# A change to a kernel

A Trainium2 kernel in raw Bass. Each change is traced through the code before it is run; then its result is given, and at the end why.

## The inputs

From the reference program:

~~~python
kernel_name = 'mk_hybrid_d1_jaxref_r4_f88e99'
~~~

The reference program's inputs, by name, type and shape:

~~~text
L0_attn_a_x: float32 [8, 1024, 256]
L0_attn_a_ln_w: float32 [256]
L0_attn_a_ln_b: float32 [256]
L0_attn_a_Wq: float32 [256, 256]
L0_attn_a_Wk: float32 [256, 256]
L0_attn_a_Wv: float32 [256, 512]
L0_attn_a_Wg: float32 [256, 512]
L0_attn_a_g_norm_w: float32 [128]
L0_attn_a_Wo: float32 [512, 256]
L0_attn_b_wq: float32 [256, 256]
L0_attn_b_bq: float32 [256]
L0_attn_b_wk: float32 [256, 256]
L0_attn_b_bk: float32 [256]
L0_attn_b_wv: float32 [256, 256]
L0_attn_b_bv: float32 [256]
L0_attn_b_wo: float32 [256, 256]
L0_attn_b_bo: float32 [256]
L0_attn_b_rel_bias: float32 [32, 16]
L0_ffn_W_r: float32 [256, 256]
L0_ffn_W_k: float32 [256, 256]
L0_ffn_W_v: float32 [256, 256]
L0_ffn_mu_r: float32 [256]
L0_ffn_mu_k: float32 [256]
~~~

## The kernel

This version passes the check below. Parts that the changes do not touch are left out, as marked.

~~~python
from contextlib import ExitStack
import concourse.bass as bass
from concourse import mybir
F32 = mybir.dt.float32
F32R = mybir.dt.float32r
ALU = mybir.AluOpType
ACT = mybir.ActivationFunctionType
AX_X = mybir.AxisListType.X
P = 128
EPS = 1e-5
RET_HEADS = 4
HEADS = 16
BUCKETS = 32
PARTS = 2
HALF = 64
RUNS = ((0, 0, 2), (32, 1, 1))
FIXED = 32
BIAS_ROW = 48
MAX_ROW = 63
COLS = (1, 3, 0, 2)
RING = 12
LAG = 2
AHEAD = 22
SLOTS = 2
KEY_ORDER = ((0, 4, 1, 5, 2, 6, 3, 7), (3, 0, 4, 1, 5, 2, 6, 7))
class Tally:
    def __init__(self, sem, each, step=1):
        self.sem, self.each, self.step = sem, each, step
    def at(self, b, n):
        return (b + 1) * (self.each * self.step) + n * self.step
def band(half, j):
    lo, hi = P * j - 512 * half, P * j + 2 * P - 512 * half
    a, z = max(lo, 0), min(hi, 512)
    return (a, z, a - lo) if a < z else None
def build(nc, ins, out):
    x, ln_w, ln_b, Wq, Wk, Wv, Wg, g_norm_w, Wo = ins[:9]
    wq, bq, wk, bk, wv, bv, wo, bo, rel_bias, W_r, W_k, W_v, mu_r, mu_k = ins[9:23]
    c_ident, c_cos, c_sin, c_decay, c_mask, c_gamma, c_onehot, c_rows = ins[23:]
    B, T, D = x.shape
    NT = T // P
    NG = NT // 4
    C = D // P
    DK, DV = D // RET_HEADS, 2 * D // RET_HEADS
    HD = D // HEADS
    NU = HEADS * NT
    NS = HEADS // 4 * 2 * NT
    with ExitStack() as ctx:
        def sb(name, shape, dt=F32):
            return ctx.enter_context(nc.sbuf_tensor(name, shape, dt))
        def sem(name):
            return ctx.enter_context(nc.semaphore(name))
        tallies = {"pe": [], "act": [], "dve": [], "pool": [], "sp": []}
        def tally(owner, name, each, step=1):
            t = Tally(sem(name), each, step)
            tallies[owner].append(t)
            return t
        def count(name):
            return sem(name)
        psum = ctx.enter_context(nc.psum_tensor("psum", [P, 8, 512], F32))
        bank = [psum[:, i, :] for i in range(8)]
        ident = sb("ident", [P, P])
        cos = sb("cos", [P, NT, DK])
        sin = sb("sin", [P, NT, DK])
# ... lines 64 to 68 left out
        WT = sb("WT", [P, 7, C, D])
        W_R, W_K, W_V, A_Q, A_K, A_V, A_O = range(7)
        vec = sb("vec", [P, 24])
        LN_W, LN_B, BQ, BK, BV, MU_R, MU_K, GW, NU_R, NU_K = [slice(2 * i, 2 * i + 2) for i in range(10)]
# ... lines 73 to 76 left out
        SQ = sb("SQ", [P, HEADS // 2, T], F32R)
        SK = sb("SK", [P, HEADS // 2, T], F32R)
# ... lines 79 to 90 left out
        S = sb("S", [P, 2, DV])
# ... lines 92 to 108 left out
        Z = sb("Z", [P, 7680])
        def cut(at, n):
            return Z[:, at:at + n]
        qkr = cut(0, 1024).rearrange("p (a n) -> p a n", a=2)
        kT = cut(1024, 512).rearrange("p (a c n) -> p a c n", a=2, c=2)
        AT = cut(1536, 512)
        zn = cut(2048, 512).rearrange("p (a n) -> p a n", a=2)
        zT = cut(2560, 512).rearrange("p (a c n) -> p a c n", a=2, c=C)
        ra = cut(3072, 512)
        rb = cut(3584, 512)
# ... lines 119 to 129 left out
        scratch = nc.dram_tensor("bias_scratch", (HEADS, 384), F32, kind="Internal").ap()
        rows_scratch = nc.dram_tensor("bias_rows", (P, HEADS * 384), F32, kind="Internal").ap()
        parts_scratch = nc.dram_tensor("parts", (2, HEADS, PARTS, HD, T), F32, kind="Internal").ap()
# ... lines 133 to 161 left out
        z_tp = tally("pe", "z_tp", NT)
        z_T = tally("act", "z_T", 2 * NT)
        p_qk = tally("pe", "p_qk", NT)
        p_v = tally("pe", "p_v", NT)
        p_g = tally("pe", "p_g", NT)
        rope_ab = tally("dve", "rope_ab", 3 * NT)
        rope_sum = tally("pool", "rope_sum", NT)
        rope_qk = tally("pool", "rope_qk", NT)
        qk_tp = tally("pe", "qk_tp", NT)
        kq_T = tally("act", "kq_T", 3 * NT)
        att = tally("pe", "att", NT)
# ... lines 173 to 175 left out
        p_st = tally("pe", "p_st", NT - 1)
        s_upd = tally("dve", "s_upd", 2 * (NT - 1))
        o_sq = tally("act", "o_sq", 4 * NT)
        o_arg = tally("pool", "o_arg", NT)
# ... lines 180 to 229 left out
        w_tp = tally("pe", "w_tp", 4)
        w_T_early = tally("dve", "w_T_early", 2)
        w_T = tally("act", "w_T", 2)
        p_wo = tally("pe", "p_wo", 4)
        x_att = tally("dve", "x_att", 4)
        def prime(eng, owner):
            for t in tallies[owner]:
                eng.sem_inc(t.sem, t.each * t.step)
        def need(eng, t, b, n):
            eng.wait_ge(t.sem, t.at(b, n))
        def reach(eng, done, n):
            if n > 0:
                eng.wait_ge(done, n)
        def norm_at(b, n):
            if n < 4:
                return 4 * b + 2 * max(b - 1, 0) + n
            return 4 * min(b + 2, B) + 2 * b + n - 4
        def mix_at(b, q):
            if q < 2:
                return 2 * b + 2 * max(b - 1, 0) + q
            return 2 * min(b + 2, B) + 2 * b + q - 2
        def stand_alone(eng):
            eng.nop(nofuse=True)
        bands = [band((s // 8) % 2, KEY_ORDER[(s // 8) % 2][s % 8]) for s in range(NS)]
        banded = [sum(z is not None for z in bands[:s + 1]) for s in range(NS)]
        units = [min(NU, AHEAD + 2 * (s + 1)) for s in range(NS)]
        def unit(u):
            blk, ii, hh = u // 16, u % 16 // 4, u % 4
            return blk // 2 * 4 + hh, blk % 2 * 4 + ii, blk, hh * 4 + ii
        def qk_order(n):
            return n // 4, n // 2 % 2, n % 2
        def step(s):
            hg, half = s // 16, s // 8 % 2
            return hg, half, KEY_ORDER[half][s % 8]
        ROWS_END = units.index(NU) + 1
        W_IN = (0, 2, 2, 6)
        W_OUT = (1, 0, 3, 7)
        LN_BANK = (0, 0, 0, 0, 4, 4)
        K_BANK = (2, 2, 6, 6)
        def row_bank(c):
            return bank[c % 3]
        def col_bank(n):
            return bank[3 + n % 3]
        def sum_bank(k):
            return bank[6 + k % 2]
        def rows_of(h, n=HALF):
            return slice(HALF * (h % 2), HALF * (h % 2) + n)
        def block_before(s):
            return (s + 3) // 8 if (s + 3) % 8 == 0 and 0 < (s + 3) // 8 < 8 else None
        def output_before(s):
            return (s - 11) // 8 if s >= 11 and (s - 11) % 8 == 0 else None
        SHARES = (slice(0, 4), slice(4, 8), slice(8, 16))
        N_TABLES, N_RAW, N_CONST = 6, 7, 19
        def max_rows_in(eng, blk):
            h0, q0 = blk // 2 * 4, blk % 2 * 512
            for hh in range(4):
                r = HALF * (hh % 2) + MAX_ROW
                eng.dma_start(SQ_words[r:r + 1, (h0 + hh) // 2, q0:q0 + 512],
                              mrow[4 * hh:4 * hh + 4, blk % 2, :].bitcast(F32)).then_inc(mx_in[blk % 2].sem, 16)
        block = ctx.enter_context(nc.Block())
        @block.sync
        def _(sp):
            prime(sp, "sp")
            xv = x.rearrange("b (t p) d -> b p t d", p=P)
            ov = out.rearrange("b (t p) d -> b p t d", p=P)
            for b in range(2):
                sp.dma_start(X_of[b], xv[b]).then_inc(x_in[b], 16)
            def load(dst, src, done):
                sp.dma_start(dst, src, allow_slow_non_contiguous=True).then_inc(done, 16)
            load(ident[:, :], c_ident, s_tables)
            load(xkT[0:BUCKETS, 0, 0:384], c_onehot, s_tables)
            load(xkT[0:BUCKETS, 1, 0:HEADS], rel_bias, s_tables)
            load(xkT[0:HEADS, 1, 32:64], rel_bias.rearrange("k h -> h k"), s_tables)
            load(xrT[:, 0, :], bass.AP(rel_bias.tensor, 0, [[0, P], [1, BUCKETS * HEADS]]), s_tables)
            load(xrT[:, 1, 0:64], c_rows, s_tables)
            for i, w in enumerate((W_r, W_k, W_v, wq, wk, wv, wo)):
                load(raw[:, i], w.rearrange("(c p) n -> p c n", p=P), s_raw)
            vectors = ((LN_W, ln_w), (LN_B, ln_b), (BQ, bq), (BK, bk), (BV, bv), (MU_R, mu_r), (MU_K, mu_k))
            for at, v in vectors:
# ... lines 309 to 331 left out
            def spread_directly(b, s):
                need(sp, c_lo, b, 3 + s)
                stack = (SQ_words, SK_words)[s]
                for h in range(4):
                    for group, part in enumerate(((1, 0, 0), (0, 1, 0))[s]):
                        r0 = HALF * (h % 2) + HD * group
                        sp.dma_start(stack[r0:r0 + HD, h // 2, :],
                                     split[0][s][HD * h:HD * h + HD, part, :].bitcast(F32))\
                            .then_inc(spread_first[s].sem, 16)
            def parts_store(b, h, s):
                need(sp, c_lo, b, 4 * h + 3 + s)
                p0 = (64, 0)[h]
                done = (first_out, parts_out)[h][s]
                for part in range(PARTS):
                    slot = (1 - part, part)[s]
                    sp.dma_start(parts_scratch[s, (4, 8)[h]:8 * h + 8, slot],
                                 split[h][s][p0:P, part, :].bitcast(F32)).then_inc(done.sem, 16)
            def spread_rows(b, share, s):
                heads = SHARES[share]
                need(sp, (first_out, parts_out)[share - 1][s], b, 2)
                stack = (SQ_words, SK_words)[s]
                for row, q_slot, length in RUNS:
                    slot = (q_slot, 0)[s]
                    for half in range(2):
                        r0 = HALF * half + row
                        sp.dma_start(stack[r0:r0 + HD * length, heads.start // 2:heads.stop // 2, :],
                                     parts_scratch[s, heads.start + half:heads.stop:2, slot:slot + length]
                                     .rearrange("h k d n -> (k d) h n")).then_inc(spread[share].sem, 16)
            def store(b):
                for g in range(NG):
                    reach(sp, x_ffn, 2 * mix_at(b, 2 + g) + 2)
                    sp.dma_start(ov[b, :, 4 * g:4 * g + 4], X_of[b % 2][:, 4 * g:4 * g + 4, :]).then_inc(stored[g].sem, 16)
# ... lines 364 to 380 left out
                    if blk == 4 and 0 < b < B - 1:
                        for g in range(NG):
                            need(sp, stored[g], b - 1, 1)
                        sp.dma_start(X_of[(b + 1) % 2], xv[b + 1]).then_inc(x_in[(b + 1) % 2], 16)
            store(B - 1)
            for g in range(NG):
                need(sp, stored[g], B - 1, 1)
            for i in range(2):
                sp.wait_ge(x_in[i], 16 * (B // 2))
        @block.tensor
        def _(pe):
            prime(pe, "pe")
            pe.wait_ge(s_tables, 16 * N_TABLES)
            pe.matmul(bank[7][0:HEADS, 0:384], xkT[0:BUCKETS, 1, 0:HEADS], xkT[0:BUCKETS, 0, 0:384],
                      start=True, stop=True).then_inc(s_dist, 1)
            pe.wait_ge(s_raw, 16 * N_RAW)
            for w in range(7):
                for ci in range(C):
                    for co in range(C):
                        mm = pe.transpose(bank[w][:, ci * D + co * P:ci * D + co * P + P],
                                          raw[:, w, co, ci * P:ci * P + P], ident[:, :])
                mm.then_inc(s_wt, 1)
            pe.wait_ge(s_wts, 7)
            pe.wait_ge(s_bvb, 2)
            for c in range(C):
                mm = pe.matmul(bank[0][:, 0:D], nrm[:, 0, c * P:c * P + P], WT[:, A_O, c, :],
                               start=c == 0, stop=c == C - 1)
            mm.then_inc(s_bvo, 1)
            pe.wait_ge(s_cbias, 1)
            pe.wait_ge(s_exp, 1)
            pe.wait_ge(s_bank6, 1)
            pe.wait_ge(s_zero, 6)
            pe.wait_ge(s_rowq, HEADS)
            pe.wait_ge(s_rowsk, 32)
            def z_transposes(b, t):
                need(pe, z_norm, b, t + 1)
                if t == 0:
                    need(pe, x_att, b - 1, 2)
                else:
                    need(pe, s_upd, b, 2 * (t - 1))
                    need(pe, z_T, b, 2 * t)
                    need(pe, w_T, b - 1, 2)
                for c in range(C):
                    mm = pe.transpose(bank[6 if t else 0][:, c * P:c * P + P], zn[:, t % 2, c * P:c * P + P], ident[:, :])
                mm.then_inc(z_tp.sem, 1)
            def project(b, t, dst, c0, done):
                for c in range(C):
                    mm = pe.matmul(bank[dst], zT[:, t % 2, c, :], Wqkvg[:, c, c0:c0 + 512],
                                   start=c == 0, stop=c == C - 1)
                mm.then_inc(done.sem, 1)
            def ln_transposes(b, n):
                at = norm_at(b, n)
                reach(pe, fn_norm, 4 * at + 4)
                reach(pe, fn_T, 2 * at)
                if n == 4 and b < B - 1:
                    need(pe, vx_cp, b + 1, 2)
                if n == 4 and b == B - 1:
                    need(pe, e_p, b, 4 * NS)
                if n == 5:
                    reach(pe, r_tanh, 2 * mix_at(b, 2) + 2)
                for c in range(C):
                    for i in range(4):
                        mm = pe.transpose(bank[LN_BANK[n] + c][:, i * P:i * P + P], nrm[:, i, c * P:c * P + P],
                                          ident[:, :])
                    mm.then_inc(fn_tp, 1)
            def mix_k(b, q, o):
                at = mix_at(b, q)
                if q < 2:
                    reach(pe, k_relu, 2 * at + o - 1)
                elif q == 2:
                    reach(pe, kv_r, 2 * mix_at(min(b + 1, B - 1), 1) + o + 1)
                    if b == B - 1:
                        need(pe, x_att, b, 4)
                else:
                    reach(pe, kv_r, 2 * mix_at(b, 2) + o + 1)
                for c in range(C):
                    if o == 0:
                        reach(pe, mix_b, 4 * at + c + 1)
                    mm = pe.matmul(bank[K_BANK[q] + o], WT[:, W_K, c, o * P:o * P + P], xkT[:, c, :],
                                   start=c == 0, stop=c == C - 1)
                mm.then_inc(p_k, 1)
            def mix_r(b, q, pr):
                at = mix_at(b, q)
# ... lines 464 to 469 left out
                if q == 2:
                    need(pe, vx_cp, min(b + 1, B - 1), 4)
                    reach(pe, fn_T, 2 * norm_at(b, 4) + 2)
                if q == 3:
# ... lines 474 to 493 left out
            def channel_mix(b):
                mix_kv(b, 0, 0)
                ln_transposes(b, 1)
                mix_kv(b, 0, 1)
                for o in range(2):
                    mix_k(b, 1, o)
                for pr in range(2):
                    mix_r(b, 1, pr)
                for pr in range(2):
                    mix_kv(b, 1, pr)
            def last_mix_and_rows(b):
                rows = 0
                def some_rows(n):
                    nonlocal rows
                    for u in range(rows, rows + n):
                        score_rows(b, u, 0)
                        score_rows(b, u, 1)
                    rows += n
# ... lines 512 to 551 left out
            def qk_project(b, n):
                h, g, side = qk_order(n)
                need(pe, c_lo, b, n - 1)
                for c in range(C):
                    mm = pe.matmul(bank[2 + n % 2], WT[:, A_Q + side, c, h * P:h * P + P],
                                   nT[:, c, 1 + 512 * g:513 + 512 * g], start=c == 0, stop=c == C - 1)
                mm.then_inc(p_qkT.sem, 1)
            def v_project(b, pr):
                need(pe, vx_cp, b, pr - 1)
                if pr >= 2 and b > 0:
                    reach(pe, fn_T, 2 * norm_at(b - 1, 4) + 2)
                for i in range(2):
                    t = 2 * pr + i
                    for c in range(C):
                        mm = pe.matmul(bank[4 + pr % 2][:, i * D:i * D + D], nT[:, c, 1 + t * P:1 + t * P + P],
                                       WT[:, A_V, c, :], start=c == 0, stop=c == C - 1)
                mm.then_inc(p_vx.sem, 1)
            def rows_wait(b, u):
                if u == 0:
                    need(pe, spread_first[0], b, 12)
                    need(pe, spread_first[1], b, 12)
                for share in (1, 2):
                    if u == NT * SHARES[share].start:
                        need(pe, spread[share], b, 8)
# ... lines 576 to 589 left out
            def max_transpose(b, blk):
                need(pe, mx_f, b, blk + 1)
                if blk < 2:
                    reach(pe, kv_r, 2 * (mix_at(b - 1, 3) if b > 0 else mix_at(b, 1)) + 2)
                else:
                    need(pe, o_n, b, blk - 1)
                pe.transpose(sum_bank(blk)[0:16, 0:P], mx[:, blk, :], ident[:, :]).then_inc(mx_tp.sem, 1)
            def score_cols(b, s, i):
                hg, half, j = step(s)
# ... lines 599 to 601 left out
                if n < 3:
                    need(pe, vx_cp, b, 4)
                    if b > 0:
                        reach(pe, r_tanh, 2 * mix_at(b - 1, 3) + 2)
                else:
                    need(pe, e_p, b, n - 2)
                h = 4 * hg + COLS[i]
# ... lines 609 to 611 left out
            def output_copied(b, k):
                if k == 6:
                    need(pe, o_cp_6, b, 1)
                else:
                    need(pe, o_cp, b, k + 1 if k < 6 else 7)
            def weigh(b, s, part):
                hg, half, j = step(s)
                if part == 0:
                    if bands[s]:
                        need(pe, e_band, b, 4 * banded[s])
                    else:
                        need(pe, e_p, b, 4 * s + 4)
                    if s % 8 == 0:
# ... lines 625 to 632 left out
            def output_transposes(b, k):
                output_copied(b, k)
                for i in range(4):
                    mm = pe.transpose(sum_bank(k)[:, i * P:i * P + P], oT[:, i * P:i * P + P], ident[:, :])
                mm.then_inc(o_tp.sem, 1)
            def w_transposes(b, pr):
                need(pe, o_n, b, 7 + pr // 2)
                if pr == 0:
                    need(pe, mx_r, b, 2 * NU)
                elif pr == 2:
                    need(pe, x_att, b, 2)
                for i in range(2):
                    for c in range(C):
                        mm = pe.transpose(bank[W_IN[pr]][:, (2 * i + c) * P:(2 * i + c) * P + P],
                                          aO[:, 2 * pr + i, c * P:c * P + P], ident[:, :])
                mm.then_inc(w_tp.sem, 1)
            def w_project(b, pr):
                need(pe, *((w_T_early, b, pr + 1) if pr < 2 else (w_T, b, pr - 1)))
                if pr == 2:
                    need(pe, e_p, b, 4 * NS)
                for i in range(2):
                    for c in range(C):
                        mm = pe.matmul(bank[W_OUT[pr]][:, i * D:i * D + D],
                                       aT[:, pr % 2, (2 * i + c) * P:(2 * i + c) * P + P],
                                       WT[:, A_O, c, :], start=c == 0, stop=c == C - 1)
                mm.then_inc(p_wo.sem, 1)
            def y_transposes(b, u):
                need(pe, y_h, b, 4 * u + 4)
                need(pe, x1, b, u)
                if u == 0:
                    need(pe, x_att, b - 1, 4)
                for i in range(4):
                    mm = pe.transpose(bank[7][:, i * P:i * P + P], y[:, i * P:i * P + P], ident[:, :])
                mm.then_inc(y_tp.sem, 1)
            def y_project(b, u):
                need(pe, y_T, b, u + 1)
                for h in range(RET_HEADS):
                    mm = pe.matmul(bank[7][:, 0:D], yT[:, h * P:h * P + P], WoS[:, h, :],
                                   start=h == 0, stop=h == 3)
                mm.then_inc(p_w.sem, 1)
            def first_projects(b):
                need(pe, z_T, b, 2)
                need(pe, x_att, b - 1, 2)
                project(b, 0, 0, 0, p_qk)
                project(b, 0, 1, 512, p_v)
            z_transposes(0, 0)
            first_projects(0)
            for b in range(B):
                for t in range(NT + 1):
                    if t == NT:
                        need(pe, rope_ab, b, 3 * NT)
                        need(pe, v_cp, b, NT)
                        ln_transposes(b, 0)
                    if 0 < t < NT:
                        need(pe, z_T, b, 2 * t + 2)
                        need(pe, rope_ab, b, 3 * t)
                        project(b, t, 0, 0, p_qk)
                    if 3 <= t <= NT:
                        y_project(b, t - 3)
                    if 1 <= t <= NT:
                        u = t - 1
                        need(pe, kq_T, b, 3 * u + 3)
                        need(pe, att_m, b, u)
                        if u == 0:
                            need(pe, e_p, b - 1, 4 * NS)
                        for pr in range(2):
                            mm = pe.matmul(bank[4][:, 256 * pr:256 * pr + 256], kT[:, u % 2, pr, :],
                                           qbd[:, u % 2, pr, :, :].rearrange("p a n -> p (a n)"),
                                           start=True, stop=True)
                        mm.then_inc(att.sem, 1)
                    if 0 < t < NT:
                        need(pe, v_cp, b, t)
                        project(b, t, 1, 512, p_v)
                    if 1 <= t <= NT:
                        need(pe, att_m, b, u + 1)
                        need(pe, v_cp, b, u + 1)
                        need(pe, s_upd, b, 2 * u)
                        need(pe, y_h, b, 4 * u)
                        for h in range(RET_HEADS):
                            o = bank[5][:, h * DV:h * DV + DV]
                            mm = pe.matmul(o, AT[:, h * P:h * P + P], v_sb[:, u % 2, h * DV:h * DV + DV],
                                           start=True, stop=u == 0)
                            if u > 0:
                                mm = pe.matmul(o, qbd[:, u % 2, h // 2, h % 2, :], S[:, h // 2, :],
                                               start=False, stop=True)
                        mm.then_inc(p_o.sem, 1)
                        if u < NT - 1:
                            need(pe, z_T, b, 2 * u + 4)
                            for h in range(RET_HEADS):
                                mm = pe.matmul(bank[6][64 * (h % 2):64 * (h % 2) + 64, (h // 2) * DV:(h // 2) * DV + DV],
                                               qkr[:, u % 2, 256 + h * DK:256 + h * DK + DK],
                                               v_sb[:, u % 2, h * DV:h * DV + DV], start=True, stop=True,
                                               skip_group_check=True)
                            mm.then_inc(p_st.sem, 1)
                    if t < NT:
                        need(pe, gate, b, t)
                        if t == 0:
                            need(pe, w_T, b - 1, 1)
                        project(b, t, 2, 1024, p_g)
                        if t + 1 < NT:
                            z_transposes(b, t + 1)
                        need(pe, rope_qk, b, t + 1)
                        need(pe, kq_T, b, 3 * t)
                        if t == 0:
                            need(pe, x_att, b - 1, 3)
                        for i in range(4):
                            mm = pe.transpose(bank[3][:, i * P:i * P + P], qkr[:, t % 2, i * P:i * P + P], ident[:, :])
                        mm.then_inc(qk_tp.sem, 1)
                    if 2 <= t <= NT:
                        y_transposes(b, t - 2)
                need(pe, gate, b, NT)
                need(pe, kq_T, b, 3 * NT)
                mix_k(b, 0, 0)
                y_project(b, NT - 2)
                y_transposes(b, NT - 1)
                mix_k(b, 0, 1)
                y_project(b, NT - 1)
                mix_r(b, 0, 0)
                mix_r(b, 0, 1)
                need(pe, s_upd, b, 2 * (NT - 1))
                channel_mix(b)
                ln_transposes(b, 2)
                reach(pe, k_relu, 2 * mix_at(b, 1) + 2)
                reach(pe, fn_T, 2 * norm_at(b, 2) + 2)
                reach(pe, r_tanh, 2 * mix_at(b, 1) + 2)
                for n in range(8):
                    if n == 2:
                        v_project(b, 0)
                        ln_transposes(b, 3)
                        v_project(b, 1)
                        reach(pe, fn_T, 2 * norm_at(b, 3) + 2)
                    if n == 6 and b > 0:
                        ln_transposes(b - 1, 4)
                    qk_project(b, n)
                v_project(b, 2)
                if b > 0:
                    mix_k(b - 1, 2, 0)
                v_project(b, 3)
                if b > 0:
                    mix_k(b - 1, 2, 1)
                last_mix_and_rows(b)
                for s in range(NS + LAG):
# ... lines 775 to 782 left out
                    if s == NS and b + 1 < B:
                        z_transposes(b + 1, 0)
                    if s >= LAG:
                        weigh(b, s - LAG, 0)
# ... lines 787 to 810 left out
        def _(act):
            prime(act, "act")
            act.wait_ge(s_tables, 16 * N_TABLES)
            for half in range(2):
                r = slice(HALF * half + FIXED, HALF * half + HALF)
                nc.scalar.activation(SK[r, 0, :].rearrange("p (k n) -> p k n", n=P),
                                     xrT[r, 1, 0:8].unsqueeze(2).to_broadcast([FIXED, 8, P]),
                                     ACT.Identity).then_inc(s_rowk, 1)
            act.wait_ge(s_dist, 1)
            act.wait_ge(s_top, 1)
            nc.scalar.activation(kact[0:HEADS, 0, 0:384], bank[7][0:HEADS, 0:384], ACT.Exp,
                                 bias=frs[0:HEADS, 0:1]).then_inc(s_exp, 1)
            for w in range(7):
                act.wait_ge(s_wt, w + 1)
                scale = {A_Q: 0.25, W_V: 0.5}.get(w, 1.0)
                nc.scalar.activation(WT[:, w].rearrange("p c n -> p (c n)"), bank[w], ACT.Identity,
                                     scale=scale).then_inc(s_wts, 1)
            act.wait_ge(s_const, 16 * N_CONST)
            act.wait_ge(s_table, 16)
            def share(b, q, n, i, c):
                g = q % 2
                dst, mu, used = ((xkT, MU_K, p_k), (xrT, MU_R, p_r))[i]
                reach(act, fn_T, 2 * norm_at(b, n) + c + 1)
                reach(act, used, 2 * mix_at(b, q))
                nc.scalar.activation(dst[:, c, :], nT[:, c, 1 + 512 * g:513 + 512 * g], ACT.Identity,
                                     scale=vec[:, mu.start + c:mu.start + c + 1]).then_inc(mix_a, 1)
            def ln_copies(b, n):
                g = n % 2
                if n < 2:
                    reach(act, mix_b, 4 * mix_at(b, 0))
                elif n < 4:
                    reach(act, mix_b, 4 * mix_at(b, 0) + 8)
                elif b < B - 1:
                    need(act, p_qkT, b + 1, (6, 8)[g])
                    need(act, p_vx, b + 1, (2, 4)[g])
                for c in range(C):
                    reach(act, fn_tp, 2 * norm_at(b, n) + c + 1)
                    nc.scalar.copy(nT[:, c, 1 + 512 * g:513 + 512 * g], bank[LN_BANK[n] + c]).then_inc(fn_T, 1)
                    if n not in (2, 3):
                        share(b, n % 2 + (0, 2)[n // 4], n, 0, c)
            def shares(b, q):
                for c in range(C):
                    share(b, q, q % 2 + (0, 4)[q // 2], 1, c)
            def relus(b, q, chunks=(0, 1)):
                at = mix_at(b, q)
                if q == 2:
                    need(act, spread_first[0], min(b + 1, B - 1), 12)
                    need(act, first_out[0], min(b + 1, B - 1), 2)
                for o in chunks:
                    reach(act, p_k, 2 * at + o + 1)
                    reach(act, p_kv, 2 * at)
                    nc.scalar.activation(kact[:, o, :], bank[K_BANK[q] + o], ACT.Relu).then_inc(k_relu, 1)
            def tanhs(b, q):
                at = mix_at(b, q)
                for pr in range(2):
                    reach(act, p_r, 2 * at + pr + 1)
                    reach(act, x_ffn, 2 * at + pr - 1)
                    nc.scalar.activation(th[:, pr, :], bank[4 + pr], ACT.Tanh, scale=0.5)\
                        .then_inc(r_tanh, 1)
            def channel_mix(b):
                tanhs(b, 0)
                ln_copies(b, 1)
                shares(b, 1)
                relus(b, 1)
                tanhs(b, 1)
            def last_mix_begins(b):
                ln_copies(b, 4)
                shares(b, 2)
            def last_mix(b):
                relus(b, 2)
                tanhs(b, 2)
                ln_copies(b, 5)
                shares(b, 3)
                relus(b, 3)
                tanhs(b, 3)
            def z_copies(b, t):
                need(act, z_tp, b, t + 1)
                for c in range(C):
                    need(act, p_g, b, t - 1)
                    nc.scalar.activation(zT[:, t % 2, c, :], bank[6 if t else 0][:, c * P:c * P + P], ACT.Identity,
                                         scale=vec[:, LN_W.start + c:LN_W.start + c + 1],
                                         bias=vec[:, LN_B.start + c:LN_B.start + c + 1]).then_inc(z_T.sem, 1)
            def v_copy(b, t):
                need(act, p_v, b, t + 1)
                need(act, *((p_o, b, 0) if t == 1 else (p_st, b, max(t - 1, 0))))
                nc.scalar.copy(v_sb[:, t % 2, :], bank[1]).then_inc(v_cp.sem, 1)
            z_copies(0, 0)
            v_copy(0, 0)
            for b in range(B):
                for t in range(NT + 2):
                    if t == NT:
                        ln_copies(b, 0)
                    if 0 < t < NT:
                        v_copy(b, t)
                    if 1 <= t <= NT:
                        u = t - 1
                        need(act, p_o, b, u + 1)
                        need(act, o_arg, b, u - 1)
                        need(act, o_sq, b, 4 * u)
                        for h in range(RET_HEADS):
                            nc.scalar.activation(sq_junk[:, h * DV:h * DV + DV], bank[5][:, h * DV:h * DV + DV], ACT.Square,
                                                 accum_out=oss[:, u % 2, h:h + 1]).then_inc(o_sq.sem, 1)
                    if t < NT:
                        need(act, p_g, b, t + 1)
                        need(act, y_h, b, 4 * (t - 1))
                        nc.scalar.activation(gt[:, t % 2, :], bank[2], ACT.Tanh, scale=0.5)\
                            .then_inc(g_tanh.sem, 1)
                        if t + 1 < NT:
                            z_copies(b, t + 1)
                        need(act, qk_tp, b, t + 1)
                        need(act, p_o, b, t - 1)
                        quad = bank[3].rearrange("p (a n) -> p a n", a=4)
                        nc.scalar.copy(qbd[0:64, t % 2, :, 0, :], quad[0:64, 0:2, :]).then_inc(kq_T.sem, 1)
                        nc.scalar.copy(qbd[64:128, t % 2, :, 1, :], quad[64:128, 0:2, :]).then_inc(kq_T.sem, 1)
                        nc.scalar.copy(kT[:, t % 2, :, :], quad[:, 2:4, :]).then_inc(kq_T.sem, 1)
                    if t >= 2:
                        need(act, y_tp, b, t - 1)
                        need(act, p_w, b, t - 2)
                        nc.scalar.copy(yT[:, :], bank[7]).then_inc(y_T.sem, 1)
                    if t == NT:
                        shares(b, 0)
                        relus(b, 0, (0,))
                relus(b, 0, (1,))
                channel_mix(b)
                def v_copies(pr):
                    need(act, p_vx, b, pr + 1)
                    nc.scalar.copy(Vx[:, 2 * pr:2 * pr + 2, :, 0:HD],
                                   bank[4 + pr % 2].rearrange("p (t h d) -> p t h d", t=2, h=HEADS))\
                        .then_inc(vx_cp.sem, 1)
                ln_copies(b, 2)
                for n in range(8):
                    h, g, s = qk_order(n)
                    if n == 2:
                        v_copies(0)
                        ln_copies(b, 3)
                        v_copies(1)
                    if n == 6 and b > 0:
                        last_mix_begins(b - 1)
                    need(act, p_qkT, b, n + 1)
                    at = (BQ, BK)[s].start + h
                    nc.scalar.activation(split[h][s][:, 0, 512 * g:512 * g + 512], bank[2 + n % 2],
                                         ACT.Identity, bias=vec[:, at:at + 1]).then_inc(c_hi.sem, 1)
                v_copies(2)
                v_copies(3)
                def max_rows(blk):
                    need(act, mx_tp, b, blk + 1)
                    need(act, mx_in[blk % 2], b, 4 * (blk // 2))
                    nc.scalar.mul(mrow[:, blk % 2, :], sum_bank(blk)[0:16, 0:P], -1.0).then_inc(mx_row.sem, 1)
                def output_copy(k):
                    need(act, e_pv, b, 8 * k + 8)
                    need(act, o_tp, b, k)
                    nc.scalar.copy(oT[:, :], sum_bank(k)).then_inc(o_cp.sem, 1)
                def w_copy(pr):
                    need(act, w_tp, b, pr + 1)
                    need(act, p_wo, b, pr - 1)
                    nc.scalar.copy(aT[:, pr % 2, :], bank[W_IN[pr]]).then_inc(w_T.sem, 1)
# ... lines 967 to 973 left out
                for s in range(NS):
                    need(act, e_pv, b, max(s - 2, 0))
                    for i in range(4):
                        n = 4 * s + i
# ... lines 978 to 984 left out
                if b + 1 < B:
                    z_copies(b + 1, 0)
                output_copy(7)
                if b + 1 < B:
# ... lines 989 to 994 left out
        def _(dve):
            prime(dve, "dve")
            chain = 0
            def link(i):
                nonlocal chain
                chain += 1
                i.then_inc(s_chain, 1)
                dve.wait_ge(s_chain, chain)
            def z_norms(b, t):
                need(dve, z_tp, b, t - 1)
                if t == 0:
                    need(dve, e_pv, b - 1, 62)
                nc.vector.tensor_scalar(zn[:, t % 2, :], X_of[b % 2][:, t, :], mv[:, t, 0:1], rs2[:, 1, t:t + 1],
                                        ALU.subtract, ALU.mult).then_inc(z_norm.sem, 1)
            def ln1_stats(b):
                dve.wait_ge(x_in[b % 2], 16 * (b // 2 + 1))
                for t in range(NT):
                    nc.vector.bn_stats(stat[:, t, :], X_of[b % 2][:, t, :]).then_inc(ln1_stat.sem, 1)
                need(dve, resid, b, 0)
                need(dve, ln1_stat, b, NT)
                stand_alone(dve)
                for t in range(NT):
                    nc.vector.bn_aggr(mv[:, t, :], stat[:, t, :]).then_inc(ln1_mv.sem, 1)
            def ln1_scales(b):
                need(dve, ln1_rs, b, 2)
                z_norms(b, 0)
                nc.vector.tensor_scalar(one_r[:, :], rs2[:, 0, :], 1.0, None, ALU.add).then_inc(ln1_sc.sem, 1)
                nc.vector.scalar_tensor_tensor(neg_mr[:, :], mv[:, :, 0], -1.0, rs2[:, 0, :], ALU.mult, ALU.mult)\
                    .then_inc(ln1_sc.sem, 1)
# ... lines 1024 to 1027 left out
            dve.wait_ge(s_tables, 16 * N_TABLES)
            nc.vector.tensor_reduce(frs[0:HEADS, 0:1], xkT[0:HEADS, 1, 32:64], AX_X, ALU.max, negate=True)\
                .then_inc(s_top, 1)
            table = xrT[:, 0, :].rearrange("p (k h) -> p h k", k=BUCKETS)
# ... lines 1032 to 1036 left out
            where1 = xrT[:, 1, 16:24].unsqueeze(1).to_broadcast([P, HEADS, 8])
            link(nc.vector.tensor_reduce(top, table, AX_X, ALU.max))
            link(nc.vector.tensor_tensor(d0, table[:, :, 0], top, ALU.subtract))
            link(nc.vector.tensor_tensor(d1, table[:, :, BUCKETS - 1], top, ALU.subtract))
# ... lines 1041 to 1068 left out
            def ln_stats(b, n):
# ... lines 1070 to 1072 left out
                elif n < 4:
                    reach(dve, x_ffn, 2 * mix_at(b, g) + 2)
                else:
                    need(dve, x_att, b, 2 * g + 2)
                reach(dve, fn_norm, 4 * at)
                for i in range(4):
                    nc.vector.bn_stats(fstat[:, i, :], X_of[b % 2][:, 4 * g + i, :]).then_inc(fn_stat, 1)
                reach(dve, fn_stat, 4 * at + 4)
                stand_alone(dve)
                for i in range(4):
                    nc.vector.bn_aggr(fmv[:, i, :], fstat[:, i, :]).then_inc(fn_mv, 1)
            def ln_norms(b, n):
                g, at = n % 2, norm_at(b, n)
                reach(dve, fn_rs, at + 1)
                reach(dve, fn_tp, 2 * at)
                for i in range(4):
                    nc.vector.tensor_scalar(nrm[:, i, :], X_of[b % 2][:, 4 * g + i, :], fmv[:, i, 0:1], frs[:, i:i + 1],
                                            ALU.subtract, ALU.mult).then_inc(fn_norm, 1)
            def mixes(b, q, sides=(0, 1), chunks=(0, 1)):
                g, n, at = q % 2, norm_at(b, q % 2 + (0, 4)[q // 2]), mix_at(b, q)
                for i in sides:
                    dst, nu = ((xkT, NU_K), (xrT, NU_R))[i]
                    for c in chunks:
                        reach(dve, fn_T, 2 * n + c + 1)
                        reach(dve, mix_a, 4 * at + 2 * i + c + 1)
                        nc.vector.scalar_tensor_tensor(dst[:, c, :], nT[:, c, 512 * g:512 + 512 * g],
                                                       vec[:, nu.start + c:nu.start + c + 1], dst[:, c, :],
                                                       ALU.mult, ALU.add).then_inc(mix_b, 1)
            def gated(b, q, prs=(0, 1)):
                at = mix_at(b, q)
                for pr in prs:
                    reach(dve, p_kv, 2 * at + pr + 1)
                    reach(dve, r_tanh, 2 * at + pr + 1)
                    nc.vector.scalar_tensor_tensor(th[:, pr, :], th[:, pr, :], 1.0, bank[6 + pr],
                                                   ALU.add, ALU.mult).then_inc(kv_r, 1)
            def x_out(b, t):
                need(dve, p_w, b, t + 1)
                need(dve, resid, b, t + 1)
                X = X_of[b % 2]
                nc.vector.tensor_tensor(X[:, t, :], bank[7][:, 0:D], X[:, t, :], ALU.add).then_inc(x1.sem, 1)
            for b in range(B):
                for t in range(NT + 1):
                    if t + 1 < NT:
                        z_norms(b, t + 1)
                    if t < NT:
                        need(dve, p_qk, b, t + 1)
                        need(dve, rope_sum, b, t)
                        qk = bank[0].rearrange("p (h a d) -> p h a d", h=8, a=2)
                        rbv = rb[:, :].rearrange("p (h a d) -> p h a d", h=8, a=2)
                        nc.vector.tensor_tensor(ra[:, :].rearrange("p (h d) -> p h d", h=8),
                                                bank[0].rearrange("p (h d) -> p h d", h=8),
                                                cos[:, t, :].unsqueeze(1).to_broadcast([P, 8, DK]), ALU.mult)\
                            .then_inc(rope_ab.sem, 1)
                        for a in range(2):
                            sn = sin[:, t, 32 * a:32 * a + 32].unsqueeze(1).to_broadcast([P, 8, DK // 2])
                            nc.vector.tensor_tensor(rbv[:, :, a, :], qk[:, :, 1 - a, :], sn, ALU.mult)\
                                .then_inc(rope_ab.sem, 1)
                    if t >= 3:
                        x_out(b, t - 3)
                    if 1 <= t <= NT:
                        u = t - 1
                        need(dve, att, b, u + 1)
                        need(dve, p_o, b, u)
                        nc.vector.tensor_tensor(AT[:, :], bank[4], mask[:, :], ALU.mult)\
                            .then_inc(att_m.sem, 1)
                        if t == NT:
                            mixes(b, 0, (0,))
                        if u < NT - 1:
                            need(dve, p_st, b, u + 1)
                            for pr in range(2):
                                new = bank[6][:, pr * DV:pr * DV + DV]
                                if u == 0:
                                    i = nc.vector.tensor_copy(S[:, pr, :], new)
                                else:
                                    need(dve, s_upd, b, 2 * u + pr - 1)
                                    i = nc.vector.scalar_tensor_tensor(S[:, pr, :], S[:, pr, :], gamma[:, pr:pr + 1],
                                                                       new, ALU.mult, ALU.add)
                                i.then_inc(s_upd.sem, 1)
                    if t == 7:
                        ln_norms(b, 0)
                    if t < NT:
                        need(dve, p_g, b, t + 1)
                        need(dve, g_tanh, b, t + 1)
                        nc.vector.scalar_tensor_tensor(gt[:, t % 2, :], gt[:, t % 2, :], 1.0, bank[2],
                                                       ALU.add, ALU.mult).then_inc(gate.sem, 1)
                    if 1 <= t <= NT:
# ... lines 1159 to 1196 left out
                def row_max(u):
                    _, _, blk, col = unit(u)
                    for k in range(2):
                        need(dve, mx_s, b, 2 * u + k + 1)
                        nc.vector.tensor_reduce(mx2[:, blk % 2, col, k:k + 1], row_bank(2 * u + k), AX_X, ALU.max)\
                            .then_inc(mx_r.sem, 1)
                    if u % 16 == 15:
                        need(dve, mx_r, b, 2 * u + 2)
                        nc.vector.tensor_reduce(mx[:, blk, :], mx2[:, blk % 2], AX_X, ALU.max).then_inc(mx_f.sem, 1)
                def attention_out(pr):
                    need(dve, p_wo, b, pr + 1)
                    need(dve, x_cb, b, pr + 1)
                    xs = X_of[b % 2][:, 2 * pr:2 * pr + 2, :].rearrange("p t n -> p (t n)")
                    nc.vector.tensor_tensor(xs, bank[W_OUT[pr]], xs, ALU.add).then_inc(x_att.sem, 1)
# ... lines 1211 to 1273 left out
        def _(pool):
# ... lines 1275 to 1277 left out
            def rsqrts(b, n):
                at = norm_at(b, n)
                reach(pool, fn_mv, 4 * at + 4)
                reach(pool, fn_norm, 4 * at)
                stand_alone(pool)
                nc.gpsimd.tensor_scalar(farg[:, :], fmv[:, :, 1], EPS, None, ALU.add).then_inc(fn_arg, 1)
                reach(pool, fn_arg, at + 1)
                nc.gpsimd.tensor_tensor(frs[:, :], farg[:, :], power[:, 0:4], ALU.pow).then_inc(fn_rs, 1)
            def squares(b, q):
                for o in range(2):
                    reach(pool, k_relu, 2 * mix_at(b, q) + o + 1)
                    nc.gpsimd.tensor_tensor(kact[:, o, :], kact[:, o, :], kact[:, o, :], ALU.mult)\
                        .then_inc(k_sq, 1)
            def adds(b, q):
                g = q % 2
                for pr in range(2):
                    reach(pool, kv_r, 2 * mix_at(b, q) + pr + 1)
                    t = 4 * g + 2 * pr
                    xs = X_of[b % 2][:, t:t + 2, :].rearrange("p t n -> p (t n)")
                    nc.gpsimd.tensor_tensor(xs, xs, th[:, pr, :], ALU.add).then_inc(x_ffn, 1)
            def last_mix(b):
                rsqrts(b, 5)
                squares(b, 2)
                adds(b, 2)
                squares(b, 3)
                adds(b, 3)
            def ln1_args(b):
                need(pool, ln1_mv, b, NT)
                need(pool, z_norm, b, 0)
                stand_alone(pool)
                nc.gpsimd.tensor_scalar(var2[:, 0, :], mv[:, :, 1], 1.0, EPS, ALU.mult, ALU.add)\
                    .then_inc(ln1_arg.sem, 1)
                nc.gpsimd.tensor_scalar(var2[:, 1, :], mv[:, :, 1], 1.0 + EPS, EPS * EPS, ALU.mult, ALU.add)\
                    .then_inc(ln1_arg.sem, 1)
            def ln1_rsqrt(b, i):
                need(pool, ln1_arg, b, i + 1)
                nc.gpsimd.tensor_tensor(rs2[:, i, :], var2[:, i, :], power[:, 0:NT], ALU.pow)\
                    .then_inc(ln1_rs.sem, 1)
# ... lines 1316 to 1318 left out
            for b in range(B):
                for t in range(NT + 1):
                    if t < NT:
                        if t == 0:
                            need(pool, ln1_sc, b, 2)
                        need(pool, rope_ab, b, 3 * t + 3)
                        nc.gpsimd.tensor_tensor(ra[:, :], ra[:, :], rb[:, :], ALU.add).then_inc(rope_sum.sem, 1)
                        need(pool, z_norm, b, t + 1)
                        nc.gpsimd.tensor_scalar(X_of[b % 2][:, t, :], X_of[b % 2][:, t, :], one_r[:, t:t + 1], neg_mr[:, t:t + 1],
                                                ALU.mult, ALU.add).then_inc(resid.sem, 1)
                        need(pool, rope_sum, b, t + 1)
                        need(pool, att, b, t)
                        nc.gpsimd.tensor_tensor(qkr[:, t % 2, :].rearrange("p (h d) -> p h d", h=8),
                                                ra[:, :].rearrange("p (h d) -> p h d", h=8),
                                                decay[:, :].unsqueeze(2).to_broadcast([P, 8, DK]), ALU.mult)\
                            .then_inc(rope_qk.sem, 1)
                    if t >= 1:
                        u = t - 1
# ... lines 1337 to 1381 left out
def shape_constants(T, D):
# ... lines 1383 to 1400 left out
    for first in (0, HALF):
        rows[first + MAX_ROW, 0:8] = 1
        for part in range(PARTS):
            for j in range(1, 8):
# ... lines 1405 to 1408 left out
                rows[r, 24] = -part
    return {
        "c_ident": np.eye(P), "c_cos": np.concatenate([c, c], 1), "c_sin": np.concatenate([-s, s], 1),
        "c_decay": decay, "c_mask": mask.reshape(P, -1), "c_gamma": gamma,
        "c_onehot": bucket[None, :] == np.arange(BUCKETS)[:, None], "c_rows": rows,
    }
_INS = ["L0_attn_a_x", "L0_attn_a_ln_w", "L0_attn_a_ln_b", "L0_attn_a_Wq", "L0_attn_a_Wk", "L0_attn_a_Wv",
# ... lines 1416 to 1418 left out
def kernel(**inputs):
# ... lines 1420 to 1426 left out
    aps = [nc.dram_tensor(n, a.shape, mybir.dt.from_np(a.dtype), kind="ExternalInput").ap()
           for n, a in arrays.items()]
    out = nc.dram_tensor("out", shape, F32, kind="ExternalOutput").ap()
    build(nc, aps, out)
    return run_bass_kernel_spmd(nc, [arrays], core_ids=[0]).results[0]["out"]
~~~

## The check

Each version is built for the chip and then run in the instruction-level simulator with its race detector on. The run must end, and the outputs must be finite and agree with the reference within bounds. A version can fail by a data race, a semaphore race, a deadlock, NaN or inf, wrong values, a read of memory that it has not written, or a refusal by the build. The simulator fills memory that was never written with NaN and refuses most reads of bytes that still belong to an earlier tile.

## Change 1, to the kernel above

~~~diff
--- before.py
+++ after.py
@@ -417,7 +417,7 @@
                 if t == 0:
                     need(pe, x_att, b - 1, 2)
                 else:
-                    need(pe, s_upd, b, 2 * (t - 1))
+                    need(pe, s_upd, b, 2 * max(t - 2, 0))
                     need(pe, z_T, b, 2 * t)
                     need(pe, w_T, b - 1, 2)
                 for c in range(C):
@@ -670,6 +670,10 @@
                     mm = pe.matmul(bank[7][:, 0:D], yT[:, h * P:h * P + P], WoS[:, h, :],
                                    start=h == 0, stop=h == 3)
                 mm.then_inc(p_w.sem, 1)
+            def qk_of(b, t):
+                need(pe, z_T, b, 2 * t + 2)
+                need(pe, rope_ab, b, 3 * t)
+                project(b, t, 0, 0, p_qk)
             def first_projects(b):
                 need(pe, z_T, b, 2)
                 need(pe, x_att, b - 1, 2)
@@ -683,10 +687,8 @@
                         need(pe, rope_ab, b, 3 * NT)
                         need(pe, v_cp, b, NT)
                         ln_transposes(b, 0)
-                    if 0 < t < NT:
-                        need(pe, z_T, b, 2 * t + 2)
-                        need(pe, rope_ab, b, 3 * t)
-                        project(b, t, 0, 0, p_qk)
+                    if 1 < t < NT:
+                        qk_of(b, t)
                     if 3 <= t <= NT:
                         y_project(b, t - 3)
                     if 1 <= t <= NT:
@@ -700,6 +702,8 @@
                                            qbd[:, u % 2, pr, :, :].rearrange("p a n -> p (a n)"),
                                            start=True, stop=True)
                         mm.then_inc(att.sem, 1)
+                    if t + 1 < NT:
+                        z_transposes(b, t + 1)
                     if 0 < t < NT:
                         need(pe, v_cp, b, t)
                         project(b, t, 1, 512, p_v)
@@ -717,7 +721,7 @@
                                                start=False, stop=True)
                         mm.then_inc(p_o.sem, 1)
                         if u < NT - 1:
-                            need(pe, z_T, b, 2 * u + 4)
+                            need(pe, z_T, b, 2 * min(u + 3, NT))
                             for h in range(RET_HEADS):
                                 mm = pe.matmul(bank[6][64 * (h % 2):64 * (h % 2) + 64, (h // 2) * DV:(h // 2) * DV + DV],
                                                qkr[:, u % 2, 256 + h * DK:256 + h * DK + DK],
@@ -729,8 +733,8 @@
                         if t == 0:
                             need(pe, w_T, b - 1, 1)
                         project(b, t, 2, 1024, p_g)
-                        if t + 1 < NT:
-                            z_transposes(b, t + 1)
+                        if t == 0:
+                            qk_of(b, 1)
                         need(pe, rope_qk, b, t + 1)
                         need(pe, kq_T, b, 3 * t)
                         if t == 0:
@@ -900,6 +904,8 @@
                 for t in range(NT + 2):
                     if t == NT:
                         ln_copies(b, 0)
+                    if t + 1 < NT:
+                        z_copies(b, t + 1)
                     if 0 < t < NT:
                         v_copy(b, t)
                     if 1 <= t <= NT:
@@ -915,8 +921,6 @@
                         need(act, y_h, b, 4 * (t - 1))
                         nc.scalar.activation(gt[:, t % 2, :], bank[2], ACT.Tanh, scale=0.5)\
                             .then_inc(g_tanh.sem, 1)
-                        if t + 1 < NT:
-                            z_copies(b, t + 1)
                         need(act, qk_tp, b, t + 1)
                         need(act, p_o, b, t - 1)
                         quad = bank[3].rearrange("p (a n) -> p a n", a=4)
@@ -1116,7 +1120,7 @@
                         z_norms(b, t + 1)
                     if t < NT:
                         need(dve, p_qk, b, t + 1)
-                        need(dve, rope_sum, b, t)
+                        need(dve, rope_qk, b, t)
                         qk = bank[0].rearrange("p (h a d) -> p h a d", h=8, a=2)
                         rbv = rb[:, :].rearrange("p (h a d) -> p h a d", h=8, a=2)
                         nc.vector.tensor_tensor(ra[:, :].rearrange("p (h d) -> p h d", h=8),
~~~

### Trace

1. The hunks, in order.
   - `z_transposes`: the `s_upd` wait for t > 0 becomes `2 * max(t - 2, 0)` (bank 6).
   - New `qk_of(b, t)`: the `z_T` and `rope_ab` waits and the projection into bank 0, increment `p_qk`.
   - PE loop head: qk projection only for 1 < t < NT.
   - PE: `z_transposes(b, t + 1)` added after the `att` matmuls (bank 6, `z_tp`).
   - PE: the wait before `p_st` becomes `2 * min(u + 3, NT)`.
   - PE: the old `z_transposes` after `p_g` goes; `qk_of(b, 1)` enters there at t = 0.
   - ACT: `z_copies(b, t + 1)` moves from after `g_tanh` to before `v_copy` (reads bank 6, writes `zT`).
   - DVE: the rope's wait becomes `rope_qk` instead of `rope_sum` (`ra`, `rb`).

2. Sizes and counts. For the tallies of step 1 used here, `need(eng, t, b, n)` waits for (b+1)·each + n, with `each` primed. `LN_BANK` and `band` use 512-column halves and `NG = NT // 4` is 2, so NT = 8. `WT` with W_IN transposes gives D = 256, so C = 2 and DV = 128. Tile transposes in bank 6 take columns 0–255, and `p_st` writes `(h // 2) * DV`, also 0–255. Bank 6 is truly shared.

3. Does a transpose overwrite state that DVE has not read? PE in iteration t now issues att(t-1), z_transposes(t+1), v, p_o(t-1), p_st(t-1). The last p_st ahead of z_transposes(t+1) is p_st(t-2).
   - t = 0: tile 1 waits `s_upd` 0; no state of this batch exists.
   - t = 1: tile 2 waits 0; p_st(0) comes later in the same iteration.
   - t = 4: tile 5 waits 2·3 = 6; p_st(2) was the last, and its updates bring the count to 6.
   - t = 6: tile 7 waits 10; p_st(4) gives 10.
   The lowered wait matches the moved position exactly.

4. Does p_st overwrite transposes that ACT has not copied? Before p_st(u), iteration u+1 issued the transposes of tile u+2, whose copies bring `z_T` to 2(u+3).
   - u = 0 waits 6, tiles 0–2.
   - u = 3 waits 12, tiles 0–5.
   - u = 5 waits 16, tiles 0–7.
   - u = 6 waits min(9, 8)·2 = 16; no transposes were added in iteration 7.
   Successive transposes wait `z_T` 2t', every earlier tile copied.

5. Can ACT and DVE read bank 6 together? The Trainium skill on PSUM counts even two reads of one bank and quadrant as a collision. DVE reads only after p_st(u), which waited for the copies of tile u+2. The next ACT read follows z_tp for tile u+3, whose transposes wait 2(u+1) of `s_upd`. The two readers alternate, so no overlap exists.

6. Batch start. z_transposes(b,1) now precedes p_g(b,0), but keeps `need(pe, w_T, b - 1, 2)`, all ACT copies of the W_IN transposes with bank 6 as the last. Those transposes waited `need(pe, o_n, b, 7 + pr // 2)`, covering normalisation of earlier outputs. ACT issues those copies before the new batch's loop, since the printed loop contains none; no wait is inverted.

7. `zT` slots. z_copies(t+1) writes slot (t+1)%2, last read for tile t-1. Its wait `need(act, p_g, b, t - 1)`, with t+1 in place, demands p_g of tiles 0..t-1. Each tile's qk and v projections precede its p_g in PE order, tile 1's included, and the skill's tensor page states matmuls complete in program order. At t = 0 it demands all of the former batch.
   Could slot 1's bytes in Z still serve the former batch at that earlier point? Part of the layout of Z is left out. The copy still follows z_tp of tile 1, hence all PE reads issued for the former batch; p_g(b,0) was never a wait on that data's consumers apart from w_T and gate, and w_T 2 is stronger than w_T 1. No printed line shows a conflict.

8. Bank 0 with qk_of(b,1) early. Its `rope_ab` wait 3·1 means DVE's three reads of tile 0 are done; `z_T` 4 means tile 1's `zT` is written. For t = 2 the head waits 6, for t = 7 it waits 21. p_qk still increments once per tile in tile order.

9. `ra` and `rb`. Formerly PE's `need(pe, rope_qk, b, t + 1)` stood before the next qk projection. Now qk_of(b,1) precedes it, so p_qk 2 no longer implies that Pool has finished reading `ra` for tile 0. Is DVE's second rope then free to overwrite it? The new `need(dve, rope_qk, b, t)` demands 1 at t = 1, and Pool's rope_qk of tile 0 comes after its rope_sum. Both `ra` and `rb` are closed; at t = 0 the count is all of the former batch.

10. Deadlock, iteration 0. PE z_transposes(1) waits z_norm 2, from DVE's loop head, which waits only z_tp 0 of this batch. ACT z_copies(1) then needs z_tp 2 and former p_g. DVE rope(0) needs p_qk 1 from first_projects. PE p_g(0) issues, then qk_of(1) needs those two results, neither behind the g_tanh or gate of tile 0. Pool's rope_qk(0) waits att 0, so PE's transposes of tile 0 proceed.

11. Iteration 1. DVE finishes gate(0), then z_norm of tile 2 (z_tp 1 is old) and rope(1), needing p_qk 2, already issued. PE att(0) needs kq_T 3; z_transposes(2) needs z_norm 3 and z_T 4, both available. ACT copies tile 2 first, needing p_g 1 from iteration 0, then v_copy(1). p_st(0) needs z_T 6, which stands ahead of v_copy on ACT.

12. Middle iteration 4. PE z_transposes(5) waits z_norm 6 from DVE iteration 4's head, behind DVE iteration 3. That iteration uses att(2), p_o(2), p_st(2), p_g(3), all from PE iteration 3. Pool's rope_qk(3) waits att 3, att(2) being PE iteration 3. ACT z_copies(5) waits p_g 4, tile 3, and follows the yT copy of iteration 3, which uses y_transposes(1) already issued. At t = 7 and 8 neither side issues z work. No cycle appears.

13. `zn` slots: z_norms(t+1) waits z_tp(t), covering tile t-1's transposes. `qkr` slots: Pool waits att(t), which on PE follows p_st(t-2), so the slot is free.

14. No operand changes kind: transposes still write PSUM, ACT reads PSUM and writes SBUF, and the helper is defined before its first call.

15. Forecast: no fault found. The riskiest new access is rope(1) writing `ra` while Pool may read it, closed by `need(dve, rope_qk, b, t)`; next is bank 6, closed by `2 * min(u + 3, NT)`. The version should pass.

Verdict before the run: it passes the check (chance of passing: 88 in 100).

### Result

The version passed the check. It also gave the right result on a Trainium2 chip.

## Why change 1 passed

A near version failed with a data race:

~~~text
RaceCondition: Single-core race (core 0)
WRITE(Z) without proper synchronization with prior op READ(Z) which is Pool instruction #12, but this WRITE is only synchronized with Pool instructions through #10.
Prior Instruction I-36525 :  PL TensorTensor wait:S[att]>=8 out=[dt.float32@Z_set:[[7680, 128], [1, 512]]] in=[dt.float32@Z_set+3072:[[7680, 128], [1, 512]], dt.float32@decay_set:[[8, 128], [1, 8], [0, 64]]] op=AluOpType.mult  update:S[rope_qk]++1
[cut]
~~~

From that version to this one:

~~~diff
--- before.py
+++ after.py
@@ -267,6 +267,4 @@
         LN_BANK = (0, 0, 0, 0, 4, 4)
         K_BANK = (2, 2, 6, 6)
-        def z_half(t):
-            return bank[6][:, 256:512] if t else bank[0][:, 0:256]
         def row_bank(c):
             return bank[c % 3]
@@ -420,8 +418,9 @@
                     need(pe, x_att, b - 1, 2)
                 else:
+                    need(pe, s_upd, b, 2 * max(t - 2, 0))
                     need(pe, z_T, b, 2 * t)
                     need(pe, w_T, b - 1, 2)
                 for c in range(C):
-                    mm = pe.transpose(z_half(t)[:, c * P:c * P + P], zn[:, t % 2, c * P:c * P + P], ident[:, :])
+                    mm = pe.transpose(bank[6 if t else 0][:, c * P:c * P + P], zn[:, t % 2, c * P:c * P + P], ident[:, :])
                 mm.then_inc(z_tp.sem, 1)
             def project(b, t, dst, c0, done):
@@ -723,4 +722,5 @@
                         mm.then_inc(p_o.sem, 1)
                         if u < NT - 1:
+                            need(pe, z_T, b, 2 * min(u + 3, NT))
                             for h in range(RET_HEADS):
                                 mm = pe.matmul(bank[6][64 * (h % 2):64 * (h % 2) + 64, (h // 2) * DV:(h // 2) * DV + DV],
@@ -892,5 +892,5 @@
                 for c in range(C):
                     need(act, p_g, b, t - 1)
-                    nc.scalar.activation(zT[:, t % 2, c, :], z_half(t)[:, c * P:c * P + P], ACT.Identity,
+                    nc.scalar.activation(zT[:, t % 2, c, :], bank[6 if t else 0][:, c * P:c * P + P], ACT.Identity,
                                          scale=vec[:, LN_W.start + c:LN_W.start + c + 1],
                                          bias=vec[:, LN_B.start + c:LN_B.start + c + 1]).then_inc(z_T.sem, 1)
@@ -1121,5 +1121,5 @@
                     if t < NT:
                         need(dve, p_qk, b, t + 1)
-                        need(dve, rope_sum, b, t)
+                        need(dve, rope_qk, b, t)
                         qk = bank[0].rearrange("p (h a d) -> p h a d", h=8, a=2)
                         rbv = rb[:, :].rearrange("p (h a d) -> p h a d", h=8, a=2)
~~~

The weakest place is `ra`. Pool's `rope_qk` instruction reads it, and DVE's next rope overwrites it. Before the change, PE's `need(pe, rope_qk, b, t + 1)` stood ahead of the next tile's qk projection. DVE's wait on `p_qk` therefore implied that Pool's read was done, and `need(dve, rope_sum, b, t)` was enough.

The change issues `qk_of(b, 1)` ahead of that PE wait at t = 0, so the cover is lost for tile 1. Later tiles keep it: `qk_of(b, 2)` comes after the wait of iteration 1. The new `need(dve, rope_qk, b, t)` orders DVE directly behind Pool's reader. `rope_qk` follows `rope_sum` on Pool and waits for it, so `rb` is covered too.

The near version kept `rope_sum`. Its message names the prior read: I-36525 at `Z_set+3072`, which is `ra`, with `S[att]>=8` (batch 0, tile 0) and update `rope_qk`. The write is named only as WRITE(Z); likely it is DVE's tile 1 write of `ra`. Pool's printed order is sum, residual, `rope_qk`, so #10 is likely the sum when #12 is the read. That rule, that a write must be ordered behind the last reader, comes from the message. The near version on a chip: not run.

Bank 6 stays safe through the `s_upd` wait and `2 * min(u + 3, NT)`.

The trace in hindsight. Step 9 decided it: it found that `qk_of(b, 1)` removes the cover that `p_qk` gave, and closed it with `need(dve, rope_qk, b, t)`; the near version's message shows this race. Steps 3 to 5 recount correctly: tile 5 waits 6 and tile 7 waits 10 on `s_upd`, and `p_st(0)` waits 6 and `p_st(5)` 16 on `z_T`. Step 6 infers the place of the `w_copy` calls, and step 7 leaves the aliases in `Z` open; both rest on left-out lines. The result shows no fault there in the checked run.

To carry over. When a projection is issued earlier on PE, list the PE waits it now precedes, and check whether another engine relied on its increment to know that a third engine had finished reading a buffer. A wait on the first reader's count does not cover a later reader of the same buffer.
